# Prenorm attention and a two-layer local transformer over a batch

A Trainium2 kernel in raw Bass, and a series of changes to it. Each change is traced through the code, then its result is given.

The kernel runs one trip of a `Fori(0, BATCH)` loop per batch element on every engine, and each engine walks the same `SCHEDULE` of interleaved attention and local-transformer tasks. SP loads `x_in`, shifts `xl` into `h` and stores `x_res`; Pool copies and adds in SBUF; ACT and DVE evacuate PSUM, splitting values into high and low parts; PE multiplies and transposes. PSUM banks are shared out by `Ring` objects, whose `filled` and `read` counts let PE refill a bank only after its last use has been read. Other hand-offs use `Signal` objects, which number every mark of a trip in schedule order, and DMA semaphores that rise by 16 per transfer.

## The inputs

The reference program's inputs, by name, type and shape:

~~~text
L0_attn_x: float32 [16, 512, 128]
L0_attn_W_qkv: float32 [128, 3072]
L0_attn_b_qkv: float32 [3072]
L0_attn_W_out: float32 [1024, 128]
L0_attn_b_out: float32 [128]
L0_ffn_wqkv: float32 [2, 128, 1536]
L0_ffn_q_scale: float32 [2, 64]
L0_ffn_k_scale: float32 [2, 64]
L0_ffn_wo: float32 [2, 512, 128]
L0_ffn_ln_g: float32 [2, 128]
L0_ffn_ln_b: float32 [2, 128]
L0_ffn_w1: float32 [2, 128, 682]
L0_ffn_b1: float32 [2, 682]
L0_ffn_w2: float32 [2, 341, 128]
L0_ffn_b2: float32 [2, 128]
~~~

## The kernel

This version passes the check below. Parts that the changes do not touch are left out, as marked.

~~~python
import numpy as np
from contextlib import ExitStack
import concourse.bass as bass
from concourse import mybir
F32 = mybir.dt.float32
F32R = mybir.dt.float32r
BF16 = mybir.dt.bfloat16
ALU = mybir.AluOpType
ACT = mybir.ActivationFunctionType
AX = mybir.AxisListType
BATCH, SEQ, DIM = 16, 512, 128
P = 128
TILES = SEQ // P
HEAD = 64
HEADS = 16
PAIRS = HEADS * HEAD // P
WINDOW = 64
DEPTH = 2
LHEADS = 8
LPAIRS = LHEADS * HEAD // P
INNER = LHEADS * HEAD
HID = int(DIM * 4 * 2 / 3)
HID_CHUNKS = [(c, min(P, HID - c)) for c in range(0, HID, P)]
BAND = P + WINDOW
QK_SCALE = 8.0
EPS = 1e-5
MASK_ROW = 16000.0
MASK_CAUSAL = -5.0
MASK_BAND = -float(2.0 ** 110)
CAUSAL_AT = [0, 512, 1024, 896]
CAUSAL_USES = [(0, 512, [(0, 0)]), (512, 512, [(1, 0), (3, 384)]), (1024, 256, [(2, 0)])]
MAX_USES = [[(0, 0), (1, P)], [(2, 0)], [(3, 0)]]
def attention_tasks():
    out = [[("a_proj", 0)], [("a_max", 0)], [("a_neg", 0)]]
    for p in range(PAIRS):
        more = p + 1 < PAIRS
        out += [[("a_proj", p + 1)]] if more else []
        out += [[("a_st", p, 0)]]
        out += [[("a_max", p + 1)]] if more else []
        out += [[("a_st", p, 1)], [("a_pv", p, 0)]]
        out += [[("a_neg", p + 1)]] if more else []
        out += [[("a_pv", p, 1)], [("a_ot", p)], [("a_out", p)]]
    return [t for step in out for t in step]
# ... lines 44 to 61 left out
def merged(a, b):
    out, n, m = [], 0, 0
    while n < len(a) or m < len(b):
        if m >= len(b) or (n < len(a) and n * len(b) <= m * len(a)):
            out.append(a[n])
            n += 1
        else:
            out.append(b[m])
            m += 1
    return out
SCHEDULE = [("in",)] + merged(attention_tasks(), local_tasks(0) + local_tasks(1)) + [("out",)]
def earlier(task, which):
    at = SCHEDULE.index(task)
    for k in range(at - 1, at - 1 - len(SCHEDULE), -1):
        if which(SCHEDULE[k]):
            return SCHEDULE[k], k < 0
    raise ValueError(task)
class Signal:
    def __init__(self, sem, marks):
        self.sem = sem
        self.names = [(task, m) for task in SCHEDULE for m in marks.get(task[0], ())]
        self.at = {n: k + 1 for k, n in enumerate(self.names)}
        self.count = len(self.names)
    def now(self, i, task, mark):
        return i * self.count + (self.count + self.at[task, mark])
    def before(self, i, task, mark):
        return i * self.count + self.at[task, mark]
class Ring:
    def __init__(self, banks, filled, read, marks):
        self.banks, self.filled, self.read = banks, filled, read
        n = len(banks)
        self.use = {}
        self.per_slot = [0] * n
        k = 0
        for task in SCHEDULE:
            for m in marks.get(task[0], ()):
                self.per_slot[k % n] += 1
                self.use[task, m] = (k % n, self.per_slot[k % n])
                k += 1
    def bank(self, task, mark):
        return self.banks[self.use[task, mark][0]]
    def wait_filled(self, engine, i, task, mark, before=False):
        slot, k = self.use[task, mark]
        per = self.per_slot[slot]
        engine.wait_ge(self.filled[slot], i * per + (k if before else per + k))
    def wait_read(self, engine, i, task, mark, before=False):
        slot, k = self.use[task, mark]
        per = self.per_slot[slot]
        engine.wait_ge(self.read[slot], i * per + (k if before else per + k))
    def wait_all_read(self, engine, i, uses):
        last = {self.use[u][0]: u for u in sorted(uses, key=lambda u: self.use[u][1])}
        for task, mark in last.values():
            self.wait_read(engine, i, task, mark)
    def claim(self, engine, i, task, mark):
        slot, k = self.use[task, mark]
        engine.wait_ge(self.read[slot], i * self.per_slot[slot] + (self.per_slot[slot] + k - 1))
        return self.banks[slot]
    def raise_filled(self, ins, task, mark):
        ins.then_inc(self.filled[self.use[task, mark][0]], 1)
    def raise_read(self, ins, task, mark):
        ins.then_inc(self.read[self.use[task, mark][0]], 1)
def rope_tables():
    half = np.arange(0, HEAD, 2, dtype=np.float32)
# ... lines 125 to 137 left out
def prenorm_attention_and_local_transformer(nc, x, W_qkv, b_qkv, W_out, b_out, wqkv, q_scale, k_scale,
                                            wo, ln_g, ln_b, w1, b1, w2, b2, rope, out):
    ctx = ExitStack()
    with ctx:
        def sb(name, shape, dt=F32):
            return ctx.enter_context(nc.sbuf_tensor(name, shape, dt))
        def sem(name):
            return ctx.enter_context(nc.semaphore(name))
# ... lines 146 to 204 left out
        banks = [ctx.enter_context(nc.psum_tensor(f"bank{k}", [P, 512], F32)) for k in range(8)]
        def ring(name, at, n, marks):
            return Ring(banks[at:at + n], [sem(f"{name}_filled{k}") for k in range(n)],
                        [sem(f"{name}_read{k}") for k in range(n)], marks)
# ... lines 209 to 259 left out
        def stage(k):
            src, rows, n, _ = pieces[k]
            to = scratch[0:rows, k % 4, 0:n]
            return to.rearrange("p (c n) -> p c n", c=src.shape[1]) if len(src.shape) == 3 else to
        def shifts_done(i, task):
            return i * (3 * 16 * 2 * DEPTH) + 3 * 16 * (2 * task[1] + (2 if task[0] == "f_ln" else 1))
        LAST_UP = len(HID_CHUNKS) - 1
# ... lines 267 to 270 left out
        def _(sp):
            count = 0
            def param(dst, src):
                nonlocal count
                sp.dma_start(dst, src, allow_slow_non_contiguous=True).then_inc(params, 16)
                count += 16
            param(bqkv[:, :], b_qkv.rearrange("(c p) -> p c", p=P))
            param(bout[:, :], b_out.rearrange("(p a) -> p a", a=1))
            param(lng[:, :], ln_g.rearrange("l p -> p l"))
            param(lnb[:, :], ln_b.rearrange("l p -> p l"))
            for l in range(DEPTH):
                for half in range(2):
                    for j, (c, m) in enumerate(HID_CHUNKS):
# ... lines 284 to 290 left out
                    param(scales[:, l, 2 * s + 1, hh:HEAD], src[l:l + 1, 0:hh].broadcast_to([P, hh]))
                for kind in range(4):
                    param(rope_t[:, l, kind, :, :], rope[kind].rearrange("(t p) d -> p t d", p=P))
            assert count == PARAMS, count
            for k, (src, _, _, _) in enumerate(pieces):
                if k >= 4:
                    sp.wait_ge(split_lo, k - 3)
                sp.dma_start(stage(k), src).then_inc(staged[k % 4], 16)
            half = DIM // 2
            with sp.Fori(0, BATCH) as i:
                sp.wait_ge(copy_ready.sem, copy_ready.before(i, ("in",), "c"))
                sp.sem_inc(carried["sp"], 1)
                sp.wait_ge(norm_ready.sem, norm_ready.before(i, ("in",), "n"))
                sp.sem_inc(carried["sp"], 1)
                sp.dma_start(x_in[:, :, :], x[bass.ds(i, 1)].rearrange("a (t p) d -> p (a t) d", p=P)).then_inc(x_loaded, 16)
                for task in SCHEDULE:
                    kind = task[0]
                    if kind in ("f_ht", "f_ln"):
                        if kind == "f_ln":
                            work.wait_read(sp, i, ("f_wo", task[1]), "w")
                            sp.sem_inc(carried["sp"], 1)
                        elif task[1] > 0:
                            work.wait_read(sp, i, ("f_down", task[1] - 1), "d")
                            sp.sem_inc(carried["sp"], 1)
                        else:
                            sp.wait_ge(copy_ready.sem, copy_ready.now(i, ("in",), "x"))
                            sp.sem_inc(carried["sp"], 1)
                            work.wait_filled(sp, i, ("in",), "x")
                            sp.sem_inc(carried["sp"], 1)
                        t0, prev = earlier(task, lambda t: t[0] in ("f_ht", "f_ln"))
                        work.wait_filled(sp, i, t0, "h", prev)
                        sp.sem_inc(carried["sp"], 1)
                        sp.dma_start(h[:, :, 0:half], xl[:, :, 0:half]).then_inc(shifted, 16)
                        sp.dma_start(h[1:P, :, half:DIM], xl[0:P - 1, :, half:DIM]).then_inc(shifted, 16)
                        if kind == "f_ht" and task[1] == 0:
                            sp.dma_start(h[0:1, 0, half:DIM], zero_row[:, :]).then_inc(zeroed, 16)
                        sp.dma_start(h[0:1, 1:TILES, half:DIM], xl[P - 1:P, 0:TILES - 1, half:DIM]).then_inc(shifted, 16)
                    if kind == "out":
                        sp.wait_ge(sum_ready.sem, sum_ready.now(i, task, "o"))
                        sp.sem_inc(carried["sp"], 1)
                        sp.dma_start(out[bass.ds(i, 1)].rearrange("a (t p) d -> p (a t) d", p=P), x_res[:, :, :]).then_inc(stored, 16)
            sp.wait_ge(stored, 16 * BATCH)
        @block.gpsimd
        def _(pool):
            g = nc.gpsimd
            made = [0]
            def const(ins):
                made[0] += 1
                ins.then_inc(consts, 1)
                pool.wait_ge(consts, made[0])
            def select(m, compare, fill, base, pattern, by_row):
                const(g.affine_select(out=m, in_=m, compare_op=compare, fill=fill, base=base, pattern=pattern,
                                      channel_multiplier=by_row))
# ... lines 344 to 363 left out
            assert made[0] == CONSTS, made[0]
            for sig in own["pool"]:
                pool.sem_inc(sig.sem, sig.count)
            with pool.Fori(0, BATCH) as i:
                for task in SCHEDULE:
                    kind = task[0]
                    if kind in ("in", "f_ln"):
                        pool.wait_ge(norm_ready.sem, norm_ready.now(i, task, "e"))
                        g.tensor_tensor(rstd[:, :], var_eps[:, :], minus_half[:, 0:TILES], ALU.pow).then_inc(rstd_ready.sem, 1)
                    if kind == "in":
                        pool.wait_ge(stored, 16 * i)
                        pool.sem_inc(carried["pool"], 1)
                        g.tensor_copy(x_res[:, :, :], x_in[:, :, :]).then_inc(copy_ready.sem, 1)
                        pool.wait_ge(norm_ready.sem, norm_ready.now(i, task, "n"))
                        work.wait_read(pool, i, ("out",), "t", True)
                        pool.sem_inc(carried["pool"], 1)
                        g.tensor_copy(xl[:, :, :], h[:, :, :]).then_inc(copy_ready.sem, 1)
                    elif kind == "f_ln":
                        pool.wait_ge(shifted, shifts_done(i, task))
                        g.tensor_tensor(xl[:, :, :], xl[:, :, :],
                                        b2s[:, task[1]:task[1] + 1, :].broadcast_to([P, TILES, DIM]),
                                        ALU.add).then_inc(bias_ready.sem, 1)
                    elif kind == "f_qk":
                        for s, c in enumerate("qk"):
                            if s == 1:
                                pool.wait_ge(qk_ready.sem, qk_ready.now(i, task, "q"))
                            else:
                                t0, prev = earlier(task, lambda t: t[0] == "f_qk")
                                pool.wait_ge(qk_ready.sem, (qk_ready.before if prev else qk_ready.now)(i, t0, "k"))
                            pool.wait_ge(clip_ready.sem, clip_ready.now(i, task, c))
                            g.tensor_tensor(rnorm[s][:, :], ssc[s][:, :], minus_half[:, :], ALU.pow).then_inc(rnorm_ready.sem, 1)
                            pool.wait_ge(turn_ready.sem, turn_ready.now(i, task, c))
                            g.tensor_tensor(turned, turn_a, turn_b, ALU.add).then_inc(turned_ready.sem, 1)
                            pool.wait_ge(rnorm_ready.sem, rnorm_ready.now(i, task, c))
                            pool.wait_ge(turned_ready.sem, turned_ready.now(i, task, c))
                            if task[2] > 0:
                                work.wait_filled(pool, i, ("f_qkt", task[1], task[2] - 1), c)
                            g.tensor_tensor(heads(qkn[s]), heads(turned),
                                            rnorm[s][:, :].unsqueeze(2).broadcast_to([P, LHEADS, HEAD]),
                                            ALU.mult).then_inc(qk_ready.sem, 1)
                    elif kind == "out":
                        work.wait_read(pool, i, task, "t")
                        g.tensor_tensor(x_res[:, :, :], x_res[:, :, :], out_a, ALU.add).then_inc(sum_ready.sem, 1)
        @block.scalar
        def _(act):
# ... lines 409 to 416 left out
            def high(i, task, mark, dst, src, func=ACT.Copy, **kw):
                work.wait_filled(act, i, task, mark)
                a.activation(dst, src, func, **kw).then_inc(hi_ready.sem, 1)
            with act.Fori(0, BATCH) as i:
                for task in SCHEDULE:
                    kind = task[0]
                    if kind == "in":
                        work.wait_filled(act, i, ("a_proj", PAIRS - 1), "v", True)
                        high(i, task, "x", xT[0][:, :], work.bank(task, "x")[:, :])
                    elif kind == "a_proj":
                        p = task[1]
                        t0, prev = earlier(task, lambda t: t[0] == "a_st" and t[1] % 2 == p % 2 and t[2] == 1)
                        score.wait_filled(act, i, t0, 2, prev)
                        for c, (m, dst) in enumerate((("q", Qa), ("k", Ka))):
                            high(i, task, m, dst[p % 2][0][:, :], work.bank(task, m)[:, :], ACT.Identity,
                                 bias=bqkv[:, c * PAIRS + p:c * PAIRS + p + 1])
                    elif kind in ("a_neg", "f_neg"):
                        p = task[-1]
                        st, dst = ("a_st", negT) if kind == "a_neg" else ("f_st", negfT)
                        t0, prev = earlier(task, lambda t: t[0] == st and t[-2] % 2 == p % 2 and t[-1] == 1)
                        score.wait_filled(act, i, t0, 2 if kind == "a_neg" else 1, prev)
                        work.wait_filled(act, i, task, "m")
                        work.raise_read(a.activation(dst[p % 2][:, :], work.bank(task, "m")[0:2, :].bitcast(BF16)[:, 0:SEQ],
                                                     ACT.Copy), task, "m")
                    elif kind == "a_st":
# ... lines 442 to 444 left out
                        for u, (at, n, _) in enumerate(CAUSAL_USES):
                            score.wait_filled(act, i, task, u)
                            score.raise_read(a.activation(probs[j][:, at:at + n], score.bank(task, u)[:, 0:n], ACT.Exp,
                                                          scale=float(HEAD) ** -0.5), task, u)
                    elif kind == "f_st":
# ... lines 450 to 452 left out
                        for u, n in enumerate((2 * BAND, BAND + P)):
                            score.wait_filled(act, i, task, u)
                            score.raise_read(a.activation(lprobs[j][:, 2 * BAND * u:2 * BAND * u + n],
                                                          score.bank(task, u)[:, 0:n], ACT.Exp), task, u)
# ... lines 457 to 492 left out
                    elif kind == "f_up":
                        _, l, j = task
                        m = HID_CHUNKS[j][1]
                        if j > 0:
                            work.wait_read(act, i, ("f_up", l, j - 1), "a")
                        work.wait_filled(act, i, task, "g")
                        work.raise_read(a.activation(gate[0:m, :], work.bank(task, "g")[0:m, :], ACT.Gelu,
# ... lines 500 to 503 left out
        def _(dve):
# ... lines 505 to 515 left out
            for k, (_, rows, n, parts) in enumerate(pieces):
                dve.wait_ge(staged[k % 4], 16 * (k // 4 + 1))
                dve.wait_ge(split_hi, k + 1)
                v.tensor_tensor(parts[1], scratch[0:rows, k % 4, 0:n], parts[0].bitcast(F32), ALU.subtract).then_inc(split_lo, 1)
            dve.wait_ge(tables, 4 * DEPTH)
            dve.wait_ge(split_lo, len(pieces))
            dve.wait_ge(consts, CONSTS)
            def low(i, task, mark, dst, src, hi):
                dve.wait_ge(hi_ready.sem, hi_ready.now(i, task, mark))
                work.raise_read(v.tensor_tensor(dst, src, hi.bitcast(F32), ALU.subtract), task, mark)
            def low_biased(i, task, mark, dst, bias, hi):
                dve.wait_ge(hi_ready.sem, hi_ready.now(i, task, mark))
                work.raise_read(v.scalar_tensor_tensor(dst, work.bank(task, mark)[:, :], bias, hi.bitcast(F32),
                                                       ALU.add, ALU.subtract), task, mark)
# ... lines 530 to 545 left out
            with dve.Fori(0, BATCH) as i:
                for task in SCHEDULE:
                    kind = task[0]
                    if kind == "in":
                        dve.wait_ge(x_loaded, 16 * i + 16)
                        work.wait_filled(dve, i, ("f_ln", DEPTH - 1), "h", True)
                        token_norm(i, task, x_in)
                        low(i, task, "x", xT[1][:, :], work.bank(task, "x")[:, :], xT[0][:, :])
# ... lines 554 to 564 left out
                    elif kind == "a_max":
# ... lines 566 to 568 left out
                        for j in range(2):
                            for u, parts in enumerate(MAX_USES):
                                maxima.wait_filled(dve, i, task, (j, u))
                                for t, at in parts:
                                    ins = v.tensor_reduce(neg[p % 2][:, t, j:j + 1],
# ... lines 574 to 576 left out
                    elif kind == "f_max":
# ... lines 578 to 580 left out
                        for j in range(2):
                            for u in range(2):
                                maxima.wait_filled(dve, i, task, (j, u))
                                maxima.raise_read(v.tensor_reduce(
                                    negf[p % 2][:, 2 * u:2 * u + 2, j],
# ... lines 586 to 607 left out
                    elif kind == "f_qk":
                        _, l, t = task
                        hh = HEAD // 2
                        for s, c in enumerate("qk"):
                            dve.wait_ge(squares_ready.sem, squares_ready.now(i, task, c))
                            src = heads(work.bank(task, c))
                            def table(term, a, b):
                                return rope_t[:, l, 2 * s + term, t, a:b].unsqueeze(1).broadcast_to([P, LHEADS, b - a])
# ... lines 616 to 619 left out
                            elif l > 0:
                                dve.wait_ge(lo_ready.sem, lo_ready.now(i, ("f_up", l - 1, LAST_UP), "g"))
                            else:
                                dve.wait_ge(sum_ready.sem, sum_ready.before(i, ("out",), "o"))
# ... lines 624 to 640 left out
                    elif kind in ("f_wo", "f_down"):
# ... lines 642 to 644 left out
                        else:
                            dve.wait_ge(shifted, shifts_done(i, ("f_ht", task[1])))
                        work.wait_filled(dve, i, task, m)
                        work.raise_read(v.tensor_tensor(xl[:, :, :], tiles_of(work.bank(task, m)), xl[:, :, :], ALU.add), task, m)
                    elif kind == "f_ln":
# ... lines 650 to 653 left out
                        work.raise_read(v.tensor_scalar(ln_tmp, work.bank(task, "h")[:, :], lng[:, l:l + 1],
                                                        lnb[:, l:l + 1], ALU.mult, ALU.add), task, "h")
                        dve.wait_ge(hi_ready.sem, hi_ready.now(i, task, "h"))
                        v.tensor_tensor(hT[1][:, :], ln_tmp, hT[0][:, :].bitcast(F32), ALU.subtract).then_inc(lo_ready.sem, 1)
                    elif kind == "f_up":
                        _, l, j = task
                        m = HID_CHUNKS[j][1]
                        if j > 0:
                            dve.wait_ge(hi_ready.sem, hi_ready.now(i, ("f_up", l, j - 1), "g"))
                            dve.wait_ge(lo_ready.sem, lo_ready.now(i, ("f_up", l, j - 1), "g"))
                        work.wait_read(dve, i, task, "g")
                        work.wait_filled(dve, i, task, "a")
                        work.raise_read(v.scalar_tensor_tensor(glu[0:m, :], work.bank(task, "a")[0:m, :], b1s[0:m, l, 0, j:j + 1],
                                                               gate[0:m, :], ALU.add, ALU.mult), task, "a")
                        dve.wait_ge(hi_ready.sem, hi_ready.now(i, task, "g"))
                        v.tensor_tensor(GLU[1][0:m, j, :], glu[0:m, :], GLU[0][0:m, j, :].bitcast(F32), ALU.subtract).then_inc(lo_ready.sem, 1)
                    elif kind == "out":
                        dve.wait_ge(out_ready.sem, out_ready.now(i, ("a_out", PAIRS - 1), "a"))
                        v.tensor_scalar(aT, out_acc[:, :], bout[:, 0:1], None, ALU.add).then_inc(aT_ready.sem, 1)
# ... lines 673 to 675 left out
        def _(pe):
            mm = nc.tensor.matmul
            for sig in own["pe"]:
                pe.sem_inc(sig.sem, sig.count)
            for r in (work, maxima, score, value):
                for slot, per in enumerate(r.per_slot):
                    pe.sem_inc(r.filled[slot], per)
            pe.wait_ge(consts, CONSTS)
            pe.wait_ge(split_lo, len(pieces))
            def product(dst, left, right, first=True, last=True):
                mm(dst, left[0], right[0], start=first, stop=False)
                mm(dst, left[1], right[0], start=False, stop=False)
                return mm(dst, left[0], right[1], start=False, stop=last)
            def parts(pair, *index):
                return [t[index] for t in pair]
            def transposes(i, task, mark, src):
                bank = work.claim(pe, i, task, mark)
                for t in range(TILES):
                    ins = nc.tensor.transpose(bank[:, t * P:(t + 1) * P], src(t), ident[:, :])
                work.raise_filled(ins, task, mark)
            def wait_parts(i, task, mark):
                pe.wait_ge(hi_ready.sem, hi_ready.now(i, task, mark))
                if (task, mark) in lo_ready.at:
                    pe.wait_ge(lo_ready.sem, lo_ready.now(i, task, mark))
                else:
                    work.wait_read(pe, i, task, mark)
            ALLP = slice(0, P)
            def tile(t):
                return slice(t * P, (t + 1) * P)
            with pe.Fori(0, BATCH) as i:
                for task in SCHEDULE:
# ... lines 707 to 723 left out
                    elif kind == "a_max":
                        p = task[1]
                        pe.wait_ge(hi_ready.sem, hi_ready.now(i, ("a_proj", p), "k"))
                        Q, K = Qa[p % 2][0], Ka[p % 2][0]
                        for j in range(2):
                            rows = slice(j * HEAD, (j + 1) * HEAD)
                            for u, uses in enumerate(MAX_USES):
                                bank = maxima.claim(pe, i, task, (j, u))
                                for t, at in uses:
                                    n = (t + 1) * P
                                    mm(bank[:, at:at + n], Q[rows, tile(t)], K[rows, 0:n], start=True, stop=False)
                                    ins = mm(bank[:, at + n - P:at + n], mask_row[:, :], future_q[:, :], start=False, stop=True)
                                maxima.raise_filled(ins, task, (j, u))
                    elif kind == "f_max":
                        _, l, p = task
                        if p == 0:
                            pe.wait_ge(hi_ready.sem, hi_ready.now(i, ("f_qkt", l, TILES - 1), "k"))
                        for j in range(2):
                            rows = slice(j * HEAD, (j + 1) * HEAD)
                            for u in range(2):
                                bank = maxima.claim(pe, i, task, (j, u))
                                mm(bank[:, 0:2 * BAND], mask_row[:, :], band[:, u:u + 2, :].rearrange("p a n -> p (a n)"),
                                   start=True, stop=False)
                                for k in range(2):
                                    t = 2 * u + k
                                    k0 = t * P - WINDOW if t else 0
                                    at = k * BAND + (0 if t else WINDOW)
                                    ins = mm(bank[:, at:(k + 1) * BAND], Qf[0][rows, p, tile(t)],
                                             Kf[0][rows, p, k0:(t + 1) * P], start=False, stop=(k == 1))
                                maxima.raise_filled(ins, task, (j, u))
                    elif kind in ("a_neg", "f_neg"):
                        src, other, u = (neg, "a_max", 2) if kind == "a_neg" else (negf, "f_max", 1)
                        maxima.wait_all_read(pe, i, [((other, *task[1:]), (1, k)) for k in range(u + 1)])
                        bank = work.claim(pe, i, task, "m")[0:2, :].bitcast(BF16)
                        for t in range(TILES):
                            ins = nc.tensor.transpose(bank[:, tile(t)], src[task[-1] % 2][:, t, :], identb[:, :])
                        work.raise_filled(ins, task, "m")
                    elif kind == "a_st":
                        p, j = task[1], task[2]
                        rows = slice(j * HEAD, (j + 1) * HEAD)
                        if j == 0:
                            work.wait_all_read(pe, i, [(("a_proj", p), m) for m in "qk"])
                            work.wait_read(pe, i, ("a_neg", p), "m")
                        for u, (_, _, uses) in enumerate(CAUSAL_USES):
                            bank = score.claim(pe, i, task, u)
                            for k, at in uses:
                                n = SEQ - k * P
                                queries = slice(k * P, SEQ)
                                product(bank[:, at:at + n], parts(Ka[p % 2], rows, tile(k)), parts(Qa[p % 2], rows, queries), last=False)
                                mm(bank[:, at:at + n], pick[:, j, :], negT[p % 2][:, queries], start=False, stop=False)
                                ins = mm(bank[:, at:at + P], mask_row[:, :], future_k[:, :], start=False, stop=True)
                            score.raise_filled(ins, task, u)
                    elif kind == "f_st":
                        _, l, p, j = task
                        rows = slice(j * HEAD, (j + 1) * HEAD)
                        if j == 0:
                            if p == 0:
                                work.wait_all_read(pe, i, [(("f_qkt", l, t), m) for t in range(TILES) for m in "qk"])
                            work.wait_read(pe, i, ("f_neg", l, p), "m")
                        for u in range(2):
                            bank = score.claim(pe, i, task, u)
                            total = 2 * BAND if u == 0 else BAND + P
                            mm(bank[:, 0:total], mask_row[:, :], band[:, 1:3, :].rearrange("p a n -> p (a n)")[:, 0:total],
                               start=True, stop=False)
                            for k in range(2):
                                t = 2 * u + k
                                n = min(BAND, SEQ - t * P)
                                dst = bank[:, k * BAND:k * BAND + n]
                                queries = slice(t * P, t * P + n)
                                product(dst, parts(Kf, rows, p, tile(t)), parts(Qf, rows, p, queries), first=False, last=False)
                                ins = mm(dst, pick[:, j, :], negfT[p % 2][:, queries], start=False, stop=(k == 1))
                            score.raise_filled(ins, task, u)
                    elif kind == "a_pv":
                        p, j = task[1], task[2]
                        work.wait_read(pe, i, ("a_proj", p), "v")
                        score.wait_all_read(pe, i, [(("a_st", p, j), u) for u in range(3)])
                        bank = value.claim(pe, i, task, "v")
                        for t in range(TILES):
                            for k in range(t + 1):
                                at = CAUSAL_AT[k] + (t - k) * P
                                ins = mm(bank[:, t * (HEAD + 1):(t + 1) * (HEAD + 1)], probs[j][:, at:at + P],
                                         Va[p % 2][:, k, j, :], start=(k == 0), stop=(k == t))
                        value.raise_filled(ins, task, "v")
                    elif kind == "f_pv":
                        _, l, p, j = task
                        if p == 0 and j == 0:
                            work.wait_all_read(pe, i, [(("f_v", l, t), "v") for t in range(TILES)])
                        score.wait_all_read(pe, i, [(("f_st", l, p, j), u) for u in range(2)])
                        bank = value.claim(pe, i, task, "v")
                        for t in range(TILES):
                            to = bank[:, t * (HEAD + 1):(t + 1) * (HEAD + 1)]
                            ins = mm(to, lprobs[j][:, t * BAND:t * BAND + P], Vf[:, t, 2 * p + j, :], start=True, stop=True)
                            if t > 0:
                                ins = mm(to[0:WINDOW], lprobs[j][:, t * BAND - WINDOW:t * BAND], Vf[:, t - 1, 2 * p + j, :],
                                         start=False, stop=True, skip_group_check=True)
                        value.raise_filled(ins, task, "v")
                    elif kind == "a_ot":
                        value.wait_read(pe, i, ("a_pv", task[1], 1), "v")
                        transposes(i, task, "o", lambda t: Oa[:, t, :])
                    elif kind == "f_ot":
                        value.wait_read(pe, i, ("f_pv", task[1], task[2], 1), "v")
                        transposes(i, task, "o", lambda t: Of[:, t, :])
                    elif kind == "a_out":
                        p = task[1]
                        wait_parts(i, ("a_ot", p), "o")
                        if p == 0:
                            pe.wait_ge(aT_ready.sem, aT_ready.before(i, ("out",), "a"))
                        product(out_acc[:, :], parts(Wout, ALLP, p), parts(OaT, ALLP), first=(p == 0),
                                last=(p == PAIRS - 1)).then_inc(out_ready.sem, 1)
                    elif kind == "f_ht":
                        pe.wait_ge(shifted, shifts_done(i, task))
                        if task[1] == 0:
                            pe.wait_ge(zeroed, 16 * i + 16)
                        transposes(i, task, "h", lambda t: h[:, t, :])
                    elif kind == "f_qk":
                        _, l, t = task
                        if t == 0:
                            wait_parts(i, ("f_ht", l), "h")
                        for c, m in enumerate("qk"):
                            bank = work.claim(pe, i, task, m)
                            work.raise_filled(product(bank[:, :], parts(hT, ALLP, tile(t)),
                                                      parts(Lqkv[l], ALLP, slice(c * INNER, (c + 1) * INNER))), task, m)
                    elif kind == "f_v":
                        _, l, t = task
                        bank = work.claim(pe, i, task, "v")
                        work.raise_filled(product(bank[:, :], parts(hT, ALLP, tile(t)),
                                                  parts(Lqkv[l], ALLP, slice(2 * INNER, 3 * INNER))), task, "v")
                    elif kind == "f_qkt":
                        _, l, t = task
                        for s, m in enumerate("qk"):
                            pe.wait_ge(qk_ready.sem, qk_ready.now(i, ("f_qk", l, t), m))
                            transposes(i, task, m, lambda c: qkn[s][:, tile(c)])
                    elif kind == "f_wo":
                        l = task[1]
                        wait_parts(i, ("f_ot", l, LPAIRS - 1), "o")
                        bank = work.claim(pe, i, task, "w")
                        for t in range(TILES):
                            for c in range(LPAIRS):
                                ins = product(bank[:, tile(t)], parts(OfT, ALLP, c, tile(t)), parts(Lwo[l], ALLP, c),
                                              first=(c == 0), last=(c == LPAIRS - 1))
                        work.raise_filled(ins, task, "w")
                    elif kind == "f_ln":
                        pe.wait_ge(norm_ready.sem, norm_ready.now(i, task, "n"))
                        transposes(i, task, "h", lambda t: h[:, t, :])
                    elif kind == "f_up":
                        _, l, j = task
                        c, m = HID_CHUNKS[j]
# ... lines 871 to 877 left out
                    elif kind == "f_down":
                        l = task[1]
                        wait_parts(i, ("f_up", l, LAST_UP), "g")
                        bank = work.claim(pe, i, task, "d")
                        for t in range(TILES):
# ... lines 883 to 889 left out
PARAMS = 16 * (4 + DEPTH * (2 * len(HID_CHUNKS) + 1 + 6 + 4))
CONSTS = 20
_INS = ["L0_attn_x", "L0_attn_W_qkv", "L0_attn_b_qkv", "L0_attn_W_out", "L0_attn_b_out", "L0_ffn_wqkv",
        "L0_ffn_q_scale", "L0_ffn_k_scale", "L0_ffn_wo", "L0_ffn_ln_g", "L0_ffn_ln_b", "L0_ffn_w1", "L0_ffn_b1",
        "L0_ffn_w2", "L0_ffn_b2"]
def kernel(**inputs):
# ... lines 896 to 901 left out
    for name in _INS:
        a = _np.ascontiguousarray(inputs[name])
        arrays[f"in_{name}"] = a
        args.append(nc.dram_tensor(f"in_{name}", a.shape, _mybir.dt.from_np(a.dtype), kind="ExternalInput").ap())
    rope = rope_tables()
    arrays["in_rope"] = rope
    args.append(nc.dram_tensor("in_rope", rope.shape, _mybir.dt.float32, kind="ExternalInput").ap())
    out = nc.dram_tensor("out_0", (BATCH, SEQ, DIM), _mybir.dt.float32, kind="ExternalOutput").ap()
# ... lines 910 to 913 left out
~~~

## The check

Each version is built for the chip and then run in the instruction-level simulator with its race detector on. The run must end, and the outputs must be finite and agree with the reference within bounds. A version can fail by a data race (a PSUM bank conflict among them), a semaphore race, a deadlock, NaN or inf, wrong values, a read of memory that it has not written, or a refusal by the build. The simulator fills memory that was never written with NaN and refuses most reads of bytes that still belong to an earlier tile.

## Change 1, to the kernel above

~~~diff
--- before.py
+++ after.py
@@ -297,6 +297,7 @@
                     sp.wait_ge(split_lo, k - 3)
                 sp.dma_start(stage(k), src).then_inc(staged[k % 4], 16)
             half = DIM // 2
+            sp.sem_inc(stored, 16)
             with sp.Fori(0, BATCH) as i:
                 sp.wait_ge(copy_ready.sem, copy_ready.before(i, ("in",), "c"))
                 sp.sem_inc(carried["sp"], 1)
@@ -322,14 +323,14 @@
                         sp.sem_inc(carried["sp"], 1)
                         sp.dma_start(h[:, :, 0:half], xl[:, :, 0:half]).then_inc(shifted, 16)
                         sp.dma_start(h[1:P, :, half:DIM], xl[0:P - 1, :, half:DIM]).then_inc(shifted, 16)
-                        if kind == "f_ht" and task[1] == 0:
+                        if kind == "f_ht":
                             sp.dma_start(h[0:1, 0, half:DIM], zero_row[:, :]).then_inc(zeroed, 16)
                         sp.dma_start(h[0:1, 1:TILES, half:DIM], xl[P - 1:P, 0:TILES - 1, half:DIM]).then_inc(shifted, 16)
                     if kind == "out":
                         sp.wait_ge(sum_ready.sem, sum_ready.now(i, task, "o"))
                         sp.sem_inc(carried["sp"], 1)
                         sp.dma_start(out[bass.ds(i, 1)].rearrange("a (t p) d -> p (a t) d", p=P), x_res[:, :, :]).then_inc(stored, 16)
-            sp.wait_ge(stored, 16 * BATCH)
+            sp.wait_ge(stored, 16 * BATCH + 16)
         @block.gpsimd
         def _(pool):
             g = nc.gpsimd
@@ -832,8 +833,7 @@
                                 last=(p == PAIRS - 1)).then_inc(out_ready.sem, 1)
                     elif kind == "f_ht":
                         pe.wait_ge(shifted, shifts_done(i, task))
-                        if task[1] == 0:
-                            pe.wait_ge(zeroed, 16 * i + 16)
+                        pe.wait_ge(zeroed, i * (16 * DEPTH) + 16 * (task[1] + 1))
                         transposes(i, task, "h", lambda t: h[:, t, :])
                     elif kind == "f_qk":
                         _, l, t = task
~~~

The change raises `stored` by 16 before the loop and in the final wait, issues the `zero_row` DMA at every `f_ht`, and makes PE wait on `zeroed` per layer. Two things are to be checked: whether Pool's `stored` wait of `16 * i` still keeps the `x_res` copy behind the previous `out` DMA, and whether each `zeroed` threshold implies that layer's `zero_row` DMA landed.

SP adds 16 to `stored` before the loop and each `out` DMA adds 16. At trip i, `16 * i` is met once i - 1 of the i earlier `out` DMAs have counted, so this wait alone leaves out the newest. SP issues that DMA last in trip i - 1 and the `x_in` load first in trip i, on one queue, and both spread 128 partitions over 16 engines. The Trainium skill's page "DMA: Bandwidth & Descriptors" states that when a later descriptor of an engine's queue completes, an earlier one has finished reading. DVE waits for `x_loaded` before `token_norm`, and Pool waits for `norm_ready` mark `"e"` before its copy, so `x_res` has been read. The closing wait matches 16 + 16 * 16 = 272.

Each `f_ht` issues one `zero_row` DMA, 32 counts a trip. Layer l of trip i is DMA number 2i + l + 1, and PE's threshold is 16 times that. The next zero DMA waits on `t0`, an `f_ln` transpose that PE makes after this `f_ht`, so no later count can stand in.

Verdict: it passes the check.

Result: the version passed the check.

## Change 2, to the kernel above

~~~diff
--- before.py
+++ after.py
@@ -322,7 +322,7 @@
                         sp.sem_inc(carried["sp"], 1)
                         sp.dma_start(h[:, :, 0:half], xl[:, :, 0:half]).then_inc(shifted, 16)
                         sp.dma_start(h[1:P, :, half:DIM], xl[0:P - 1, :, half:DIM]).then_inc(shifted, 16)
-                        if kind == "f_ht" and task[1] == 0:
+                        if kind == "f_ht":
                             sp.dma_start(h[0:1, 0, half:DIM], zero_row[:, :]).then_inc(zeroed, 16)
                         sp.dma_start(h[0:1, 1:TILES, half:DIM], xl[P - 1:P, 0:TILES - 1, half:DIM]).then_inc(shifted, 16)
                     if kind == "out":
~~~

The change issues the `zero_row` DMA into `h` at every `f_ht` instead of only the first layer's, leaving PE's wait on `zeroed` unchanged. Two things are to be checked: whether the later layer's `zero_row` write is ordered against the PE transposes and other accesses of `h`, and whether `zeroed` at `16 * i + 16` still implies that iteration's first zero write landed.

At layer 1's `f_ht` SP now issues four DMAs into `h`: three raise `shifted`, and the one from `zero_row` raises `zeroed`. `work.wait_filled(sp, i, t0, "h", prev)` puts that write behind the transposes of layer 0's `f_ln`. On the other side PE waits for `shifts_done(i, task)` and, with `task[1]` equal to 1, skips the `zeroed` wait. `shifted` counts only the other three DMAs. Completion is not FIFO over SP's DMAs, and the shift issued after the zero write has a slowest dimension of 3, so it vouches for at most three engines. In trip 0 the zero write takes `zeroed` from 16 to 32 while PE has waited for 16. PE's transpose of `h[:, 0, :]` reads the row being written: a data race on `h`.

`zeroed` now grows by 32 a trip, yet PE asks for `16 * i + 16`. At trip 1 that is 32, already left by trip 0, so the wait implies nothing about trip 1's write. This second fault needs a second trip; layer 1 of trip 0 comes first.

Verdict: it fails with a data race.

Result: the version failed with a data race.

~~~text
RaceCondition: Single-core race (core 0)
READ(h) without proper synchronization with prior op WRITE(h) that updates zeroed to 32, but this READ only waited on zeroed >= 16. The prior op is SDMA packets on HWDGE queue of SP (qSPDynamicHW) engines 0,1,2,3,4,5,6,7,8,9,10,11,12,13,14,15 (#74 on engine 0).
Prior Instruction I-197 :  SP DMACopy out=[dt.float32@h_set+64:[[512, 1], [4, 16], [1, 4]]] in=[dt.float32@zero_row_set:[[64, 1], [4, 16], [1, 4]]] queue=qSPDynamicHW mode=Copy oob_is_err=True cce_op=AluOpType.bypass single_packet=False ant_dge_precooked=False  update:S[zeroed]+=16
[cut]
~~~

## Change 3, to the kernel above

~~~diff
--- before.py
+++ after.py
@@ -108,10 +108,6 @@
         slot, k = self.use[task, mark]
         per = self.per_slot[slot]
         engine.wait_ge(self.read[slot], i * per + (k if before else per + k))
-    def wait_all_read(self, engine, i, uses):
-        last = {self.use[u][0]: u for u in sorted(uses, key=lambda u: self.use[u][1])}
-        for task, mark in last.values():
-            self.wait_read(engine, i, task, mark)
     def claim(self, engine, i, task, mark):
         slot, k = self.use[task, mark]
         engine.wait_ge(self.read[slot], i * self.per_slot[slot] + (self.per_slot[slot] + k - 1))
@@ -660,7 +656,6 @@
                         m = HID_CHUNKS[j][1]
                         if j > 0:
                             dve.wait_ge(hi_ready.sem, hi_ready.now(i, ("f_up", l, j - 1), "g"))
-                            dve.wait_ge(lo_ready.sem, lo_ready.now(i, ("f_up", l, j - 1), "g"))
                         work.wait_read(dve, i, task, "g")
                         work.wait_filled(dve, i, task, "a")
                         work.raise_read(v.scalar_tensor_tensor(glu[0:m, :], work.bank(task, "a")[0:m, :], b1s[0:m, l, 0, j:j + 1],
@@ -753,7 +748,8 @@
                                 maxima.raise_filled(ins, task, (j, u))
                     elif kind in ("a_neg", "f_neg"):
                         src, other, u = (neg, "a_max", 2) if kind == "a_neg" else (negf, "f_max", 1)
-                        maxima.wait_all_read(pe, i, [((other, *task[1:]), (1, k)) for k in range(u + 1)])
+                        maxima.wait_read(pe, i, (other, *task[1:]), (1, u))
+                        maxima.wait_read(pe, i, (other, *task[1:]), (1, u - 1))
                         bank = work.claim(pe, i, task, "m")[0:2, :].bitcast(BF16)
                         for t in range(TILES):
                             ins = nc.tensor.transpose(bank[:, tile(t)], src[task[-1] % 2][:, t, :], identb[:, :])
@@ -762,7 +758,8 @@
                         p, j = task[1], task[2]
                         rows = slice(j * HEAD, (j + 1) * HEAD)
                         if j == 0:
-                            work.wait_all_read(pe, i, [(("a_proj", p), m) for m in "qk"])
+                            wait_parts(i, ("a_proj", p), "q")
+                            wait_parts(i, ("a_proj", p), "k")
                             work.wait_read(pe, i, ("a_neg", p), "m")
                         for u, (_, _, uses) in enumerate(CAUSAL_USES):
                             bank = score.claim(pe, i, task, u)
@@ -778,7 +775,8 @@
                         rows = slice(j * HEAD, (j + 1) * HEAD)
                         if j == 0:
                             if p == 0:
-                                work.wait_all_read(pe, i, [(("f_qkt", l, t), m) for t in range(TILES) for m in "qk"])
+                                wait_parts(i, ("f_qkt", l, TILES - 1), "q")
+                                wait_parts(i, ("f_qkt", l, TILES - 1), "k")
                             work.wait_read(pe, i, ("f_neg", l, p), "m")
                         for u in range(2):
                             bank = score.claim(pe, i, task, u)
@@ -796,7 +794,8 @@
                     elif kind == "a_pv":
                         p, j = task[1], task[2]
                         work.wait_read(pe, i, ("a_proj", p), "v")
-                        score.wait_all_read(pe, i, [(("a_st", p, j), u) for u in range(3)])
+                        for u in range(3):
+                            score.wait_read(pe, i, ("a_st", p, j), u)
                         bank = value.claim(pe, i, task, "v")
                         for t in range(TILES):
                             for k in range(t + 1):
@@ -807,8 +806,10 @@
                     elif kind == "f_pv":
                         _, l, p, j = task
                         if p == 0 and j == 0:
-                            work.wait_all_read(pe, i, [(("f_v", l, t), "v") for t in range(TILES)])
-                        score.wait_all_read(pe, i, [(("f_st", l, p, j), u) for u in range(2)])
+                            for t in range(TILES):
+                                work.wait_read(pe, i, ("f_v", l, t), "v")
+                        for u in range(2):
+                            score.wait_read(pe, i, ("f_st", l, p, j), u)
                         bank = value.claim(pe, i, task, "v")
                         for t in range(TILES):
                             to = bank[:, t * (HEAD + 1):(t + 1) * (HEAD + 1)]
@@ -856,6 +857,7 @@
                     elif kind == "f_wo":
                         l = task[1]
                         wait_parts(i, ("f_ot", l, LPAIRS - 1), "o")
+                        wait_parts(i, ("f_ot", l, LPAIRS - 2), "o")
                         bank = work.claim(pe, i, task, "w")
                         for t in range(TILES):
                             for c in range(LPAIRS):
~~~

The change replaces `wait_all_read` with explicit waits, adds an `f_wo` wait, and drops DVE's `lo_ready` wait before `glu` is rewritten in `f_up`. Two things are to be checked: whether the next `glu` write stays ordered after the previous chunk's subtraction has read `glu`, and whether the `maxima` waits kept at `a_neg` and `f_neg` cover every reduction into `neg` and `negf`.

DVE's subtraction into `GLU[1][0:m, j, :]` reads `glu` and raises `lo_ready`; the next chunk's `v.scalar_tensor_tensor(glu[0:m, :], ...)` rewrites `glu`. Three waits now stand before that write. `hi_ready` of chunk j - 1 is the mark that the subtraction itself waited for, so it precedes it. The read of `"g"` is ACT's Gelu, which follows `work.wait_read(act, i, ("f_up", l, j - 1), "a")`, raised by the DVE product just before the subtraction. At layer 0's chunk 1 the fill of `"a"` comes from PE, whose `claim` waits for the read of chunk 0's `"a"`, raised by the DVE product just before the subtraction. None of these reaches the subtraction there, and its only increment is on `lo_ready`. Issue order on DVE's queue is no substitute for a wait, so at layer 0's chunk 1 the write to `glu` is unordered against the earlier read: a data race.

The `maxima` waits hold. DVE reduces in `j`, `u` order, `(1, u)` is the last mark, and VectorE's queue is strict FIFO, so its increment stands behind every reduction into `neg` or `negf`. The break is in `f_up`.

Verdict: it fails with a data race.

Result: the version failed with a data race.

~~~text
RaceCondition: Single-core race (core 0)
WRITE(scratch) without proper synchronization with prior op READ(scratch) which is DVE instruction #221, but this WRITE is only synchronized with DVE instructions through #220.
Prior Instruction I-2023 : DVE TensorTensor wait:S[hi_ready]>=R[DVE_tmp_2020] out=[dt.float32r@Kf_lo_set:[[2048, 128], [1, 512]]] in=[dt.float32@scratch_set+512:[[2048, 128], [1, 512]], dt.float32@Kf_hi_set:[[2048, 128], [1, 512]]] op=AluOpType.subtract  update:S[lo_ready]++1
[cut]
~~~

## Change 4, on top of change 1

~~~diff
--- before.py
+++ after.py
@@ -372,7 +372,7 @@
                         pool.wait_ge(norm_ready.sem, norm_ready.now(i, task, "e"))
                         g.tensor_tensor(rstd[:, :], var_eps[:, :], minus_half[:, 0:TILES], ALU.pow).then_inc(rstd_ready.sem, 1)
                     if kind == "in":
-                        pool.wait_ge(stored, 16 * i)
+                        pool.wait_ge(stored, 16 * i + 16)
                         pool.sem_inc(carried["pool"], 1)
                         g.tensor_copy(x_res[:, :, :], x_in[:, :, :]).then_inc(copy_ready.sem, 1)
                         pool.wait_ge(norm_ready.sem, norm_ready.now(i, task, "n"))
~~~

The change raises Pool's wait on `stored`, ahead of the copy from `x_in` into `x_res`, from `16 * i` to `16 * i + 16`. Two things are to be checked: whether reaching that threshold implies that the previous iteration's `out` DMA has finished reading `x_res`, and whether SP's increment before the loop lets the first iteration's wait be met without any `out` DMA.

In the version it starts from, SP adds 16 to `stored` before the loop, and each trip's `out` DMA adds 16. When Pool stands at `in` of trip i, SP cannot have issued that trip's `out` DMA, because it first waits for `sum_ready`, raised by Pool's last instruction of the trip. The most that `stored` can hold is 16 + 16 * i, and the new threshold equals it. Every increment of all i earlier `out` DMAs must have arrived, the previous trip's included, so `x_res` has been read before `g.tensor_copy(x_res[:, :, :], x_in[:, :, :])`.

At trip 0 the threshold is 16, which `sp.sem_inc(stored, 16)` supplies alone. Before that line the printed staging waits of SP are for `split_lo`, which DVE raises in its own setup, so they need nothing from Pool's loop. At a later trip the needed DMA was issued at the end of the previous one, after a sum that Pool had already made, so no circle forms. SP's closing `16 * BATCH + 16` is 272, the full total.

Verdict: it passes the check.

Result: the version passed the check.

## Change 5, to the kernel above

~~~diff
--- before.py
+++ after.py
@@ -108,10 +108,6 @@
         slot, k = self.use[task, mark]
         per = self.per_slot[slot]
         engine.wait_ge(self.read[slot], i * per + (k if before else per + k))
-    def wait_all_read(self, engine, i, uses):
-        last = {self.use[u][0]: u for u in sorted(uses, key=lambda u: self.use[u][1])}
-        for task, mark in last.values():
-            self.wait_read(engine, i, task, mark)
     def claim(self, engine, i, task, mark):
         slot, k = self.use[task, mark]
         engine.wait_ge(self.read[slot], i * self.per_slot[slot] + (self.per_slot[slot] + k - 1))
@@ -753,7 +749,8 @@
                                 maxima.raise_filled(ins, task, (j, u))
                     elif kind in ("a_neg", "f_neg"):
                         src, other, u = (neg, "a_max", 2) if kind == "a_neg" else (negf, "f_max", 1)
-                        maxima.wait_all_read(pe, i, [((other, *task[1:]), (1, k)) for k in range(u + 1)])
+                        maxima.wait_read(pe, i, (other, *task[1:]), (1, u))
+                        maxima.wait_read(pe, i, (other, *task[1:]), (1, u - 1))
                         bank = work.claim(pe, i, task, "m")[0:2, :].bitcast(BF16)
                         for t in range(TILES):
                             ins = nc.tensor.transpose(bank[:, tile(t)], src[task[-1] % 2][:, t, :], identb[:, :])
@@ -762,7 +759,8 @@
                         p, j = task[1], task[2]
                         rows = slice(j * HEAD, (j + 1) * HEAD)
                         if j == 0:
-                            work.wait_all_read(pe, i, [(("a_proj", p), m) for m in "qk"])
+                            wait_parts(i, ("a_proj", p), "q")
+                            wait_parts(i, ("a_proj", p), "k")
                             work.wait_read(pe, i, ("a_neg", p), "m")
                         for u, (_, _, uses) in enumerate(CAUSAL_USES):
                             bank = score.claim(pe, i, task, u)
@@ -778,7 +776,8 @@
                         rows = slice(j * HEAD, (j + 1) * HEAD)
                         if j == 0:
                             if p == 0:
-                                work.wait_all_read(pe, i, [(("f_qkt", l, t), m) for t in range(TILES) for m in "qk"])
+                                wait_parts(i, ("f_qkt", l, TILES - 1), "q")
+                                wait_parts(i, ("f_qkt", l, TILES - 1), "k")
                             work.wait_read(pe, i, ("f_neg", l, p), "m")
                         for u in range(2):
                             bank = score.claim(pe, i, task, u)
@@ -796,7 +795,8 @@
                     elif kind == "a_pv":
                         p, j = task[1], task[2]
                         work.wait_read(pe, i, ("a_proj", p), "v")
-                        score.wait_all_read(pe, i, [(("a_st", p, j), u) for u in range(3)])
+                        for u in range(3):
+                            score.wait_read(pe, i, ("a_st", p, j), u)
                         bank = value.claim(pe, i, task, "v")
                         for t in range(TILES):
                             for k in range(t + 1):
@@ -807,8 +807,10 @@
                     elif kind == "f_pv":
                         _, l, p, j = task
                         if p == 0 and j == 0:
-                            work.wait_all_read(pe, i, [(("f_v", l, t), "v") for t in range(TILES)])
-                        score.wait_all_read(pe, i, [(("f_st", l, p, j), u) for u in range(2)])
+                            for t in range(TILES):
+                                work.wait_read(pe, i, ("f_v", l, t), "v")
+                        for u in range(2):
+                            score.wait_read(pe, i, ("f_st", l, p, j), u)
                         bank = value.claim(pe, i, task, "v")
                         for t in range(TILES):
                             to = bank[:, t * (HEAD + 1):(t + 1) * (HEAD + 1)]
@@ -856,6 +858,7 @@
                     elif kind == "f_wo":
                         l = task[1]
                         wait_parts(i, ("f_ot", l, LPAIRS - 1), "o")
+                        wait_parts(i, ("f_ot", l, LPAIRS - 2), "o")
                         bank = work.claim(pe, i, task, "w")
                         for t in range(TILES):
                             for c in range(LPAIRS):
~~~

The change removes `wait_all_read` and puts explicit `wait_read` and `wait_parts` calls at its shown uses, with one more wait at `f_wo`. Two things are to be checked: whether the last-tile `wait_parts` calls at `f_st` cover every earlier tile's writes to `Kf` and `Qf`, and whether the two `maxima` waits at `a_neg` and `f_neg` cover every reduction into `neg` and `negf`.

The `f_qk` wait on `("f_qkt", task[1], task[2] - 1)` shows the tiles following each other. For tile 3, `wait_parts` first waits for `hi_ready`, and a `Signal` numbers all marks in `SCHEDULE` order, so that threshold counts tiles 0 to 2 as well. It then waits for `lo_ready`, numbered alike, or for the bank's read count, which `low` raises on the DVE subtraction that writes the low part. The Trainium skill's page "PSUM — Partial Sum Buffer" calls VectorE's queue strict FIFO and says that engine-attached updates fire on completion. Tile 3's mark thus stands behind earlier tiles' subtractions, and both `"q"` and `"k"` are waited for.

DVE reduces into `neg` for `j` 0 to 1 and `u` 0 to 2, and into `negf` for `u` 0 to 1. The first new wait is on `(1, 2)` or `(1, 1)`, the last mark of each, so by the same FIFO all six or four bank uses have been reduced. The loops in `a_pv` and `f_pv` wait for every use singly, and `f_wo` adds an earlier mark.

Verdict: it passes the check.

Result: the version passed the check.
